# A change to a kernel

A Trainium2 kernel in raw Bass. Each change is traced through the code before it is run; then its result is given, and at the end why.

## The inputs

From the reference program:

~~~python
kernel_name = 'mk_conv_attn_hybrid_d2_conv_nhwc256_c996b6'
~~~

The reference program's inputs, by name, type and shape:

~~~text
x: float32 [2, 64, 64, 256]
L0_conv_qkv_w: float32 [256, 768]
L0_conv_qkv_b: float32 [768]
L0_conv_dw_w: float32 [3, 3, 1, 768]
L0_conv_dw_b: float32 [768]
L0_conv_off_pconv_w: float32 [8, 64, 64, 3, 3]
L0_conv_off_w: float32 [8, 18, 256]
L0_conv_off_b: float32 [8, 18]
L0_conv_mask_pconv_w: float32 [64, 64, 3, 3]
L0_conv_mask_w: float32 [9, 256]
L0_conv_mask_b: float32 [9]
L0_conv_proj_w: float32 [256, 256]
L0_conv_proj_b: float32 [256]
L1_attn_Wq: float32 [3, 256, 256]
L1_attn_bq: float32 [256]
L1_attn_Wk: float32 [3, 256, 256]
L1_attn_bk: float32 [256]
L1_attn_Wv: float32 [3, 256, 256]
L1_attn_bv: float32 [256]
L1_attn_Wo: float32 [3, 256, 256]
L1_attn_bo: float32 [256]
L1_ffn_gate_w: float32 [256, 8]
L1_ffn_gate_b: float32 [8]
L1_ffn_w1: float32 [8, 256, 1024]
L1_ffn_b1: float32 [8, 1024]
L1_ffn_w2: float32 [8, 1024, 256]
L1_ffn_b2: float32 [8, 256]
~~~

## The kernel

This version passes the check below. Parts that the changes do not touch are left out, as marked.

~~~python
from contextlib import ExitStack
import concourse.bass as bass
from concourse import mybir
F32 = mybir.dt.float32
F32R = mybir.dt.float32r
U32 = mybir.dt.uint32
ALU = mybir.AluOpType
ACT = mybir.ActivationFunctionType
AX_X = mybir.AxisListType.X
P = 128
B, H, W, C = 2, 64, 64, 256
N = H * W
CH = C // P
TILES = N // P
G, K, HC = 8, 9, C // 8
CQ = C // 4
TAPS = 9
SAMPLES = G * K
OFFS = 2 * SAMPLES + K
PW = W + 2
PADDED = (H + 2) * PW
KVPAD = N + P
KVWIN = P + W + 1
MT = 3 * C // P
CHUNK = 512
CHUNKS = N // CHUNK
HEADS, HD = 8, 32
QB = 1024
QBS = N // QB
BLOCKS = N // P
ROWS = 3 * HD + 2
OWN_BLOCKS = QB // P
P_SLOTS = 4
TILE_SLOTS = 38
ROW = C + 8
PROJECT_PIECES = 33
E, F, CAP = 8, 4 * C, 5 * B * N // (4 * 8)
ROUND = float(2 ** 23)
HALF = 15
REC = 5 * SAMPLES
LOWEST = -3.0e38
class Tally:
    def __init__(self, engine, sem, base=0):
        self.engine, self.sem, self.base, self.n = engine, sem, base, 0
    def inc(self, ins):
        ins.then_inc(self.sem, 1)
        self.n += 1
    def link(self, ins):
        self.inc(ins)
        self.engine.wait_ge(self.sem, self.base + self.n)
class Stage(ExitStack):
    def __init__(self, nc):
        super().__init__()
        self.nc, self.sems = nc, []
    def __exit__(self, *error):
        super().__exit__(*error)
        if error[0] is None:
            self.nc.clear_and_free_semaphores(self.sems)
            self.nc.all_engine_barrier()
class Room:
    def __init__(self, nc, stack, stage):
        self.nc, self.stack, self.stage = nc, stack, stage
    def sb(self, name, shape, dt=F32):
        return self.stack.enter_context(self.nc.sbuf_tensor(f"{self.stage}_{name}", shape, dt))
    def ps(self, name, shape, dt=F32):
        return self.stack.enter_context(self.nc.psum_tensor(f"{self.stage}_{name}", shape, dt))
    def sem(self, name):
        sem = self.nc.alloc_semaphore(name=f"{self.stage}_{name}")
        self.stack.sems.append(sem)
        return sem
def prepare_weights(nc, stack, block, d, s, keep):
    r = Room(nc, stack, "w")
    offset_w = OffsetWeights(r)
    pconv = r.sb("pconv", [CQ, G + 1, TAPS, CQ])
    banks = [r.ps(f"ps{i}", [P, 512]) for i in range(2)]
    FILLS = 16
    zeros = r.sb("zeros", [P, E * CAP // P * ROW // FILLS])
    loaded, zeroed, made, copied = (r.sem(x) for x in ("loaded", "zeroed", "made", "copied"))
    blank, blanked, taps_out = r.sem("blank"), r.sem("blanked"), r.sem("taps_out")
    @block.sync
    def _(sp):
        sp.dma_start(pconv[:, :, :, :], d["pconv"]).then_inc(loaded, 16)
        sp.dma_start(offset_w.off_w[:, :, :], d["off_wT"].rearrange("(h p) n -> p h n", p=P)).then_inc(loaded, 16)
        sp.wait_ge(copied, TAPS + 1)
        sp.dma_start(s["taps"], offset_w.taps[:, :, :]).then_inc(taps_out, 16)
        sp.wait_ge(taps_out, 16)
    @block.gpsimd
    def _(pool):
        pool.memset(offset_w.taps[:, :, :], 0.0).then_inc(zeroed, 1)
        pool.memset(zeros[:, :], 0.0).then_inc(blank, 1)
        pool.wait_ge(blank, 1)
        for i in range(FILLS):
            pool.dma_start(s["buf"].rearrange("(i p r) n -> i p (r n)", i=FILLS, p=P)[i], zeros[:, :]).then_inc(blanked, 16)
    @block.tensor
    def _(pe):
        pe.wait_ge(loaded, 32)
        for tap in range(TAPS):
            if tap >= 2:
                pe.wait_ge(copied, tap - 1)
            for g in range(G + 1):
                a, b = 2 * K * g, min(2 * K * (g + 1), OFFS)
                mm = pe.matmul(banks[tap % 2][0:CQ, a:b], pconv[:, g, tap, :], offset_w.off_w[0:CQ, 0, a:b],
                               start=True, stop=True)
            mm.then_inc(made, 1)
        pe.wait_ge(copied, TAPS)
    @block.vector
    def _(dve):
        dve.wait_ge(zeroed, 1)
        for tap in range(TAPS):
            dve.wait_ge(made, tap + 1)
            dve.tensor_copy(offset_w.taps[0:CQ, tap, :], banks[tap % 2][0:CQ, 0:OFFS]).then_inc(copied, 1)
        dve.wait_ge(loaded, 32)
        dve.tensor_copy(offset_w.taps[CQ:P, TAPS // 2, :], offset_w.off_w[CQ:P, 0, :]).then_inc(copied, 1)
    def end(pool):
        pool.wait_ge(blanked, 16 * FILLS)
    return banks, end
def stage_maps(nc, d, s, keep):
    with Stage(nc) as stack:
        r = Room(nc, stack, "m")
        xt = r.sb("xt", [P, CH, N])
        w = r.sb("w", [P, CH, 3 * C])
        wb = r.sb("wb", [P, MT])
# ... lines 123 to 305 left out
class Tables:
    def __init__(self, nc, stack, d, s, keep, b):
# ... lines 308 to 313 left out
        self.rows = [r.sb(f"rows{i}", [P, G, 4, 2, HC]) for i in range(2)]
# ... lines 315 to 373 left out
    def corner(self, u, c):
        return (self.rows[u][:, :, c, :, :].rearrange("p g a c -> p a g c"),
                self.ps_kv[c][:, :].rearrange("p (a g c) -> p a g c", a=2, g=G))
# ... lines 377 to 407 left out
    def records(self, dve, i):
# ... lines 409 to 413 left out
        t.link(dve.tensor_scalar(self.pos[:, :, :], self.pos[:, :, :], 0.0, float(W - 1), ALU.max, ALU.min))
        t.link(dve.tensor_scalar(self.low[:, :, :], self.pos[:, :, :], ROUND, -ROUND, ALU.add, ALU.add))
        t.link(dve.tensor_tensor(self.tmp[:, :, :], self.low[:, :, :], self.pos[:, :, :], ALU.is_gt))
        t.link(dve.tensor_tensor(self.low[:, :, :], self.low[:, :, :], self.tmp[:, :, :], ALU.subtract))
        t.link(dve.tensor_tensor(self.pos[:, :, :], self.pos[:, :, :], self.low[:, :, :], ALU.subtract))
        pix = self.tmp[:, :, 0:SAMPLES]
        wx = self.pos[:, :, :].rearrange("p t (g k c) -> p t g k c", g=G, c=2)
        mask = self.off[:, :, 2 * SAMPLES:OFFS].unsqueeze(2).to_broadcast([P, 2, G, K])
        xw = self.rec[:, :, SAMPLES:3 * SAMPLES].rearrange("p t (g k c) -> p t g k c", g=G, c=2)
        yw = self.rec[:, :, 3 * SAMPLES:5 * SAMPLES].rearrange("p t (k c) -> p t k c", c=2)
        wy = self.pos[:, :, :].rearrange("p t (k c) -> p t k c", c=2)
        low2 = self.low[:, :, :].rearrange("p t (k c) -> p t k c", c=2)
        t.link(dve.scalar_tensor_tensor(out=pix, in0=low2[:, :, :, 1], scalar=float(W), in1=low2[:, :, :, 0],
                                        op0=ALU.mult, op1=ALU.add))
        dve.scalar_tensor_tensor(out=self.rec[:, :, 0:SAMPLES].bitcast(U32), in0=pix, scalar=float(G),
                                 in1=self.gcol[:, :].unsqueeze(1).to_broadcast([P, 2, SAMPLES]),
                                 op0=ALU.mult, op1=ALU.add)
        t.link(dve.tensor_tensor(xw[:, :, :, :, 1], wx[:, :, :, :, 0], mask, ALU.mult))
        dve.tensor_tensor(xw[:, :, :, :, 0], mask, xw[:, :, :, :, 1], ALU.subtract)
        dve.tensor_copy(yw[:, :, :, 1], wy[:, :, :, 1])
        t.link(dve.tensor_scalar(yw[:, :, :, 0], wy[:, :, :, 1], -1.0, 1.0, ALU.mult, ALU.add))
        dve.tensor_copy(self.tmp[:, 0, 0:1], self.pos[:, 0, 0:1]).then_inc(self.rec_ready, 1)
        assert t.n == CALC, t.n
def stage_tables(nc, d, s, keep, b):
    with Stage(nc) as stack:
        ta = Tables(nc, stack, d, s, keep, b)
        block = stack.enter_context(nc.Block())
        TURNS = TILES // 2
        @block.sync
        def _(sp):
            ta.load_constants(sp)
            for u in range(2):
                ta.load(sp, u, u)
            with sp.Fori(0, TURNS - 1) as i:
                for u in range(2):
                    ta.reload(sp, 2 * i + u, u)
                ta.store(sp, i)
            ta.store(sp, TURNS - 1)
            ta.end_sync(sp)
        @block.tensor
        def _(pe):
            with pe.Fori(0, TURNS) as i:
                for u in range(2):
                    ta.multiply(pe, i, u)
        @block.scalar
        def _(act):
            with act.Fori(0, TURNS) as i:
                for u in range(2):
                    ta.copy_out(act, i, u)
            ta.end_scalar(act)
        @block.vector
        def _(dve):
            ta.begin(dve)
            with dve.Fori(0, TURNS) as i:
                for u in range(2):
                    ta.add_bias(dve, i, u)
                ta.records(dve, i)
class Sampling:
    PIECES = 2 * HALF
    END = B * TILES * PIECES + 12
    def __init__(self, nc, stack, d, s, keep):
        r = Room(nc, stack, "sa")
        self.nc, self.d, self.s, self.keep = nc, d, s, keep
        self.rec = [r.sb(f"rec{i}", [P, REC]) for i in range(2)]
        self.q = [r.sb(f"q{i}", [P, C]) for i in range(2)]
        self.x = [r.sb(f"x{i}", [P, C]) for i in range(2)]
        self.slot = [r.sb(f"slot{g}", [P, K, 4, 2, HC]) for g in range(G)]
        self.vals = r.sb("vals", [P, 4 * K, P])
        self.proj_w = r.sb("proj_w", [P, CH, C])
        self.proj_b = r.sb("proj_b", [P, C])
        self.outT = r.sb("outT", [P, CH, P])
        self.dots = [r.sb(f"dots{i}", [P, 4, K, 4]) for i in range(2)]
        self.corner = [r.sb(f"corner{i}", [P, 4 * K, 2, 2]) for i in range(2)]
        self.logit = [r.sb(f"logit{i}", [P, 4, K]) for i in range(2)]
        self.top = [r.sb(f"top{i}", [P, 4]) for i in range(2)]
        self.prob = [r.sb(f"prob{i}", [P, 4, K]) for i in range(2)]
        self.total = [r.sb(f"total{i}", [P, 4]) for i in range(2)]
        self.share = [r.sb(f"share{i}", [P, 4]) for i in range(2)]
        ps = r.ps("sums", [P, 512])
        self.ps_sum = [ps[:, i * P:(i + 1) * P] for i in range(2)]
        self.ps_proj = ps[:, C:2 * C]
        self.const_in = r.sem("const_in")
        self.gathered = [r.sem(f"gathered{g}") for g in range(G)]
        self.values_made = r.sem("values_made")
        self.values_summed = r.sem("values_summed")
        self.logits_made = r.sem("logits_made")
        self.probs_made = r.sem("probs_made")
        self.outT_made = r.sem("outT_made")
        self.projected = r.sem("projected")
        self.biased = r.sem("biased")
        self.x1_made = r.sem("x1_made")
        self.x1_out = [r.sem(f"x1_out{i}") for i in range(2)]
        self.chain = r.sem("chain")
        self.tile_in = [r.sem(f"tile_in{i}") for i in range(2)]
        self.x_in = [r.sem(f"x_in{i}") for i in range(2)]
        self.links = 0
        self.done = {"SP": 0, "PE": 0, "ACT": 0, "DVE": 0, "POOL": 0}
    def turn(self, engine, target):
        target = min(target, self.END)
        todo = range(self.done[engine], target)
        self.done[engine] = max(target, self.done[engine])
        return todo
    def load_constants(self, sp):
        sp.dma_start(self.proj_w[:, :, :], self.d["proj_w"].rearrange("(h p) n -> p h n", p=P)).then_inc(self.const_in, 16)
        sp.dma_start(self.proj_b[:, :], self.d["proj_b"].to_broadcast([P, C])).then_inc(self.const_in, 16)
    def load_tile(self, sp, n):
        b, t, u = n // TILES, n % TILES, n % 2
        sp.dma_start(self.rec[u][:, :], self.s["rec"][b, t]).then_inc(self.tile_in[u], 16)
        sp.dma_start(self.q[u][:, :], self.s["qpix"][b, t]).then_inc(self.tile_in[u], 16)
    def load_x(self, sp, n):
        b, t, u = n // TILES, n % TILES, n % 2
        sp.dma_start(self.x[u][:, :], self.d["x"][b, t * P:(t + 1) * P, :]).then_inc(self.x_in[u], 16)
    def first_loads(self, sp):
        self.load_constants(sp)
        for n in range(2):
            self.load_tile(sp, n)
            self.load_x(sp, n)
    def sync(self, sp, target):
        for piece in self.turn("SP", target):
            n, m = divmod(piece, self.PIECES)
            if m == 11 and n >= 1:
                sp.wait_ge(self.x1_made, n)
                b, t = divmod(n - 1, TILES)
                sp.dma_start(self.s["x1"][b, t], self.x[(n - 1) % 2][:, :]).then_inc(self.x1_out[(n - 1) % 2], 16)
            if m == 24 and 1 <= n < B * TILES - 1:
                sp.wait_ge(self.x1_out[(n - 1) % 2], 16 * ((n + 1) // 2))
                self.load_x(sp, n + 1)
            if m == 2 * HALF - 3 and n + 2 < B * TILES:
                sp.wait_ge(self.values_made, G * n + 5)
                self.load_tile(sp, n + 2)
    def stored_at(self, n):
        return self.PIECES * (n + 1) + 12
    def stored(self, sp, n):
        for u in range(2):
            sp.wait_ge(self.x1_out[u], 16 * ((n + 2 - u) // 2))
    def gather(self, pool, n, g):
        if g == 0:
            pool.wait_ge(self.tile_in[n % 2], 32 * (n // 2) + 32)
        if n > 0:
# ... lines 553 to 559 stand in the diff
                in_=self.s["table"][n // TILES].rearrange("t p (g n) -> (t p g) n", g=G),
                in_offset=bass.IndirectOffsetOnAxis(ap=self.rec[n % 2][:, g * K + k:g * K + k + 1].bitcast(U32), axis=0),
            ).then_inc(self.gathered[g], 16)
    def pool(self, pool, target):
        todo = [j for j in range(self.done["POOL"], B * TILES * G) if self.freed(j) + HALF <= target]
        for j in todo:
            self.gather(pool, j // G, j % G)
        self.done["POOL"] += len(todo)
    def freed(self, j):
        n, g = divmod(j, G)
        return self.PIECES * (n - 1) + HALF * (g // 4) + 11 + g % 4
    def vector(self, dve, target):
        for piece in self.turn("DVE", target):
            n, m = divmod(piece, self.PIECES)
            if m == 9 and n >= 1:
                self.add_residual(dve, n - 1)
            if n < B * TILES:
                t = Tally(dve, self.chain, self.links)
                self.piece(dve, t, n, m)
                self.links += t.n
    def tile_start(self, dve, t, n):
        u = n % 2
        dve.wait_ge(self.tile_in[u], 32 * (n // 2) + 32)
        if n:
            dve.wait_ge(self.values_made, G * n)
        for i in range(2):
            w = self.rec[u][:, SAMPLES + i * SAMPLES:SAMPLES + (i + 1) * SAMPLES].rearrange("p (k x) -> p k x", x=2)
            v = self.rec[u][:, (3 + i) * SAMPLES:(4 + i) * SAMPLES].rearrange("p (k y) -> p k y", y=2)
            t.inc(dve.tensor_tensor(self.corner[i][:, :, :, :], v.unsqueeze(3).to_broadcast([P, 4 * K, 2, 2]),
                                    w.unsqueeze(2).to_broadcast([P, 4 * K, 2, 2]), ALU.mult))
    def q_times_k(self, dve, t, n, g):
        dve.wait_ge(self.gathered[g], 16 * K * n + 16 * K)
        k = self.slot[g][:, :, :, 0, :].rearrange("p k c n -> p (k c) n")
        q = self.q[n % 2][:, g * HC:(g + 1) * HC].unsqueeze(1).to_broadcast([P, 4 * K, HC])
        t.inc(dve.tensor_tensor(k, k, q, ALU.mult))
    def scores(self, dve, t, n, g):
        k = self.slot[g][:, :, :, 0, :].rearrange("p k c n -> p (k c) n")
        dve.wait_ge(self.chain, t.base + t.n)
        t.inc(dve.tensor_reduce(self.dots[g // 4][:, g % 4, :, :].rearrange("p k c -> p (k c)"), k, AX_X, ALU.add))
    def logits(self, dve, t, n, i):
        dots = self.dots[i][:, :, :, :].rearrange("p g k c -> p (g k) c")
        dve.wait_ge(self.chain, t.base + t.n)
        t.link(dve.tensor_tensor(dots, dots, self.corner[i][:, :, :, :].rearrange("p k y x -> p k (y x)"), ALU.mult))
        t.link(dve.tensor_reduce(self.logit[i][:, :, :].rearrange("p g k -> p (g k)"), dots, AX_X, ALU.add))
        t.link(dve.tensor_reduce(self.top[i][:, :], self.logit[i][:, :, :], AX_X, ALU.max))
        dve.tensor_tensor(self.logit[i][:, :, :], self.logit[i][:, :, :],
                          self.top[i][:, :].unsqueeze(2).to_broadcast([P, 4, K]), ALU.subtract).then_inc(self.logits_made, 1)
    def weights(self, dve, t, n, i):
        dve.wait_ge(self.probs_made, 2 * n + i + 1)
        t.link(dve.tensor_reduce(self.total[i][:, :], self.prob[i][:, :, :], AX_X, ALU.add))
        t.link(dve.reciprocal(self.share[i][:, :], self.total[i][:, :]))
        t.link(dve.tensor_tensor(self.prob[i][:, :, :], self.prob[i][:, :, :],
                                 self.share[i][:, :].unsqueeze(2).to_broadcast([P, 4, K]), ALU.mult))
        c = self.corner[i][:, :, :, :].rearrange("p k y x -> p k (y x)")
        p = self.prob[i][:, :, :].rearrange("p g k -> p (g k)").unsqueeze(2).to_broadcast([P, 4 * K, 4])
        t.link(dve.tensor_tensor(c, c, p, ALU.mult))
    def piece(self, dve, t, n, slot):
        i, m = divmod(slot, HALF)
        if slot == 0:
            self.tile_start(dve, t, n)
        if m < 8 and m % 2 == 0:
            self.q_times_k(dve, t, n, 4 * i + m // 2)
        elif m < 8:
            self.scores(dve, t, n, 4 * i + m // 2)
        elif m == 8:
            self.logits(dve, t, n, i)
        elif m == 10:
            self.weights(dve, t, n, i)
        elif m > 10:
            self.values(dve, n, 4 * i + m - 11)
    def values(self, dve, n, g):
        i, j = divmod(g, 4)
        if j == 0 and 2 * n + i > 0:
            dve.wait_ge(self.values_summed, 2 * n + i)
        v = self.slot[g][:, :, :, 1, :].rearrange("p k c n -> p (k c) n")
        w = self.corner[i][:, j * K:(j + 1) * K, :, :].rearrange("p k y x -> p (k y x)").unsqueeze(2)
        dve.tensor_tensor(self.vals[:, :, j * HC:(j + 1) * HC], v, w.to_broadcast([P, 4 * K, HC]), ALU.mult)\
            .then_inc(self.values_made, 1)
    def add_residual(self, dve, n):
        u = n % 2
        if n == 0:
            dve.wait_ge(self.const_in, 32)
        dve.wait_ge(self.x_in[u], 16 * (n // 2) + 16)
        dve.tensor_tensor(self.x[u][:, :], self.x[u][:, :], self.proj_b[:, :], ALU.add).then_inc(self.biased, 1)
        dve.wait_ge(self.biased, n + 1)
        dve.wait_ge(self.projected, n + 1)
        dve.tensor_tensor(self.x[u][:, :], self.ps_proj, self.x[u][:, :], ALU.add).then_inc(self.x1_made, 1)
    def scalar(self, act, target):
        for piece in self.turn("ACT", target):
            n, m = divmod(piece, self.PIECES)
            if m % HALF == 9 and n < B * TILES:
                self.exps(act, n, m // HALF)
            if m == HALF + 7 and n < B * TILES:
                self.copy_out(act, n, 0)
            if m == 7 and n >= 1:
                self.copy_out(act, n - 1, 1)
    def exps(self, act, n, i):
        act.wait_ge(self.logits_made, 2 * n + i + 1)
        act.activation(self.prob[i][:, :, :], self.logit[i][:, :, :], ACT.Exp, scale=float(HC) ** -0.5)\
            .then_inc(self.probs_made, 1)
    def copy_out(self, act, n, i):
        act.wait_ge(self.values_summed, 2 * n + i + 1)
        if i == 0 and n > 0:
            act.wait_ge(self.projected, n)
        act.activation(self.outT[:, i, :], self.ps_sum[i], ACT.Copy).then_inc(self.outT_made, 1)
    PARTS = 6
    def tensor(self, pe, target):
        for piece in self.turn("PE", target):
            n, m = divmod(piece, self.PIECES)
            if 1 <= m < 1 + self.PARTS and n >= 1:
                self.sum_values(pe, n - 1, 1, m - 1)
            if m == 8 and n >= 1:
                self.project(pe, n - 1)
            if HALF + 1 <= m < HALF + 1 + self.PARTS and n < B * TILES:
                self.sum_values(pe, n, 0, m - HALF - 1)
    def sum_values(self, pe, n, i, part):
        if part == 0:
            pe.wait_ge(self.values_made, G * n + 4 * i + 4)
# ... lines 678 to 681 left out
        step = 4 * K // self.PARTS
        for j in range(part * step, (part + 1) * step):
            mm = pe.matmul(self.ps_sum[i], self.vals[:, j, :], self.keep.ident[:, :],
                           start=(j == 0), stop=(j == 4 * K - 1), is_transpose=True)
# ... lines 686 to 1128 left out
class Attention:
# ... lines 1130 to 1368 left out
    def fall_item(self, n):
        before = [run for run in self.runs[:n] if run.merge]
        return self.turning(self.turns[before[-1].n])[1] + 1
# ... lines 1372 to 1740 left out
def stage_mix_route(nc, d, s, keep, out):
    with Stage(nc) as stack:
# ... lines 1743 to 1762 left out
        exps, hot, rank, each, before, work = (r.sb(n, [P, TILES, E]) for n in ("exps", "hot", "rank", "each", "before", "work"))
# ... lines 1764 to 1930 left out
        def _(dve):
# ... lines 1932 to 1988 left out
            def send(b):
# ... lines 1990 to 1998 left out
                t.link(dve.tensor_copy(before[:, :, :], each[:, :, :]))
                step, src, dst = 1, before, work
# ... lines 2001 to 2258 left out
def scratch(nc):
    def dram(name, shape, dt=F32):
        return nc.dram_tensor(f"s_{name}", shape, dt).ap()
    return {
# ... lines 2263 to 2278 left out
        "table": [dram(f"table{b}", [TILES, P, G * 4 * 2 * HC]) for b in range(B)],
# ... lines 2280 to 2305 left out
def lay_out(inputs):
# ... lines 2307 to 2311 left out
    base = np.stack([pts * (2 * g + 1) for g in range(G)]).reshape(1, SAMPLES, 2)
    grid = np.stack([gx.reshape(-1), gy.reshape(-1)], -1)[:, None, :] + base
    io = {
# ... lines 2315 to 2321 left out
        .reshape(G + 1, CQ, CQ, TAPS).transpose(1, 0, 3, 2),
# ... lines 2323 to 2325 left out
        "gcol": np.tile(np.repeat(np.arange(G), K), (P, 1)).astype(f),
# ... lines 2327 to 2364 left out
~~~

## The check

Each version is built for the chip and then run in the instruction-level simulator with its race detector on. The run must end, and the outputs must be finite and agree with the reference within bounds. A version can fail by a data race, a semaphore race, a deadlock, NaN or inf, wrong values, a read of memory that it has not written, or a refusal by the build. The simulator fills memory that was never written with NaN and refuses most reads of bytes that still belong to an earlier tile.

## Change 1, to the kernel above

~~~diff
--- before.py
+++ after.py
@@ -553,7 +553,7 @@
             pool.wait_ge(self.values_made, G * (n - 1) + g + 1)
         if G * n + g > 0:
             before = G * n + g - 1
-            pool.wait_ge(self.gathered[before % G], 16 * K * (before // G + 1))
+            pool.wait_ge(self.gathered[before % G], 16 * K * (before // G) + 16 * 7)
         for k in range(K):
             pool.indirect_dma_start(
                 out=self.slot[g][:, k, :, :, :].rearrange("p c a n -> p (c a n)"), out_offset=None,
~~~

### Trace

1. The diff has one hunk, in `gather`. For `before = G*n + g - 1`, the Pool queue's wait on `self.gathered[before % G]` drops from `16*K*(before//G + 1)` to `16*K*(before//G) + 16*7`. K = 9, so the requirement within a round goes from 144 to 112. The semaphores are `gathered0..7`. The buffers behind them are `slot[g]`, written by the gathers, and `rec[n % 2]`, read as offsets. No shape, address, bank or increment changes.

2. Values by hand. At n=0, g=0, `G * n + g > 0` is false, so there is no wait; nine gathers are issued, each `.then_inc(self.gathered[g], 16)`, 144 in all. At n=0, g=1, before = 0: the wait is `gathered[0] >= 112`, formerly 144. At n=1, g=0, before = 7: `gathered[7] >= 112`. A middle trip n=10, g=3 has before = 82: `gathered[2] >= 1440 + 112 = 1552`, formerly 1584. The last tile is n = 2*32 - 1 = 63, with g=7 and before = 510: `gathered[6] >= 9072 + 112 = 9184`, with a final count of 9216. Every threshold lies below the total issued, so no wait starves. Deadlock is excluded.

3. Can the DVE read a slot too early? `q_times_k` still waits `self.gathered[g], 16 * K * n + 16 * K`, the full count: 144 for n=0, 1584 for n=10. That is the sum of all nine DMAs of the round. The data in `slot[g]` is complete before the first multiply, and `values` follows on the same queue. The reads stay guarded.

4. Can round n+1 add to `gathered[g]` while round n is still incomplete? Gather (n+1, g) first waits `self.values_made, G * n + g + 1`. DVE posts that count in `values(n, g)`, which follows `q_times_k(n, g)` and its full wait. So when round n+1 of a given g begins, its semaphore is already at 144*(n+1). This also protects the slot from being overwritten while read. Rounds do not mix; only increments within one round can.

5. Does `rec[u]` get reloaded under a gather still reading its offsets? `load_tile(n + 2)` waits `self.values_made, G * n + 5`. Piece 26 of tile n posts that count, after pieces 15, 17, 19 and 21 ran `q_times_k` for g = 4..7, each with a full wait; g = 0..3 came earlier. All 72 gathers of tile n have landed by then. The relaxed Pool wait does not weaken this edge.

6. What can satisfy the new wait itself? At n=0, g=1 the nine gathers have been issued back to back from Pool onto one semaphore, with no wait between them. The count 112 is seven times 16 out of nine. The Trainium skill's DMA page states that DMAs through one queue are not ordered in completion, and that SWDGE's 16 engines each post their own +1, so an intermediate count does not tell which bytes have landed. Seven whole gathers, or partial counts spread over all nine, can reach 112. The old 144 needed every increment and so had a single possible meaning.

7. Could the issue order on Pool close this? The `for k in range(K)` loop puts no wait between the gathers, and the same page says that sharing a queue does not order completions. The two not yet counted when the wait passes may be any of the nine. Nothing printed gives them separate semaphores or orders the increments.

8. Does that ambiguity harm data? By steps 3 to 5 every consumer has its own full wait, and gather g+1 writes another slot. Values, NaN and stale reads are therefore not the expected failure. The wait acted as a limit on outstanding gathers; now up to two whole gathers' worth of counts remain when the next nine are issued. These figures are not tested here against a descriptor limit, so nothing is concluded there. The printed DMA waits on `const_in` (32), `tile_in` (32 per load) and `blanked` (16*16) ask for everything issued on the semaphore at that point; beside these three, this one would be partial.

9. Weighing: no data hazard, starvation or illegal operand was found. What remains is a wait at 112 on a semaphore with nine unordered increments in flight, present from the second gather on every schedule. The race detector is forecast to report it as a wait that different increments can meet. The main doubt is whether it treats gathers of one queue as completing in order, in which case the version would pass.

Verdict before the run: it fails with a semaphore race (chance of passing: 27 in 100).

### Result

The version failed with a semaphore race.

~~~text
SemaphoreRace: Pool (I-1386) waits for semaphore $101 sa_gathered0 >= 112, which can be met by Pool (I-1359) (incremented it to 16), Pool (I-1362) (incremented it to 32), Pool (I-1365) (incremented it to 48), Pool (I-1368) (incremented it to 64), Pool (I-1371) (incremented it to 80), Pool (I-1374) (incremented it to 96), Pool (I-1377) (incremented it to 112) and also by Pool (I-1365) (incremented it to 48), Pool (I-1368) (incremented it to 64), Pool (I-1371) (incremented it to 80), Pool (I-1374) (incremented it to 96), Pool (I-1377) (incremented it to 112), Pool (I-1380) (incremented it to 128), Pool (I-1383) (incremented it to 144): on hardware the wait may pass after either.
~~~

## Trying a fix

Steps 6 and 9 found it: Pool's wait `sa_gathered0 >= 112` accepts I-1359 to I-1377 or I-1365 to I-1383, among nine unordered gathers. A repair needs a full-round count, 144 per round; taking it one gather further back keeps overlap without new semaphores or consumer changes.

~~~diff
--- before.py
+++ after.py
@@ -552,7 +552,7 @@
         if n > 0:
             pool.wait_ge(self.values_made, G * (n - 1) + g + 1)
-        if G * n + g > 0:
-            before = G * n + g - 1
-            pool.wait_ge(self.gathered[before % G], 16 * K * (before // G) + 16 * 7)
+        if G * n + g > 1:
+            before = G * n + g - 2
+            pool.wait_ge(self.gathered[before % G], 16 * K * (before // G + 1))
         for k in range(K):
             pool.indirect_dma_start(
~~~

Each Pool wait now needs all nine increments of a round, and the next round on that semaphore is issued only after it, so one set alone meets it. `q_times_k` keeps its full wait before any slot is read, and `values_made` still guards reuse. The new risk is up to eighteen gathers outstanding instead of eleven, should a queue limit be enforced. Counts never exceed 9216. That risk weighs little. Chance of passing: 85 in 100.

The patched version passed the check.

The run confirms that the full count two gathers back passes the check; the patched version was not run on a chip. It cures the fault but gives up the seven-of-nine release rule. "A repair needs a full-round count" is too strict: a separate semaphore for the first seven gathers of a round, awaited in full, would also leave one set alone to meet the wait. "Each Pool wait" holds only for those on `gathered`. "Instead of eleven" is false: 112 could be spread over all nine gathers, and tails of earlier gathers could remain too. Eighteen is right for the patched version.

## Why change 1 failed

The deciding rule comes from the message: a count that different sets of unordered increments can reach leaves open what has landed. The DMA page agrees. Before the change, 144 per round needed every increment.

Only the checker objects, as far as the printed code shows: the Pool wait hands over no data, and `q_times_k` waits for all nine gathers before `slot[g]` is read. No chip run is shown.

The trace in hindsight. The forecast was right, by the right cause. Step 6 decided it, and step 7 found no wait inside the `k` loop to supply an order.

Recounted: 1552, 1584, 9184 and 9216 hold; before = 82 gives 82 % 8 = 2 and 82 // 8 = 10. Step 5's pieces hold too: `q_times_k` for g = 4..7 runs at 15, 17, 19, 21, and `values` for g = 4 at 26. Step 4 holds as well: its `values_made` wait is the first line of the hunk in change 1, and its guard `if n > 0:` stands in the kernel listing.

Step 8's two gathers' worth of counts is the remainder of the one gather waited for; gathers before it could leave a remainder as well. The result settles step 9's doubt for this wait: the checker does not take the increments of these gathers, in flight on one semaphore, as landing in order, though they share one queue. In the patched version the wait for gather 82 stands before gather 84, at 1584, which is its full count.

To carry over. When a wait on a semaphore shared by several DMAs in flight is lowered below the sum of all their increments, check whether different subsets can reach the new count; an early release can use its own semaphore, awaited in full, or a full wait on an earlier round of DMAs. A lower count is also safe where the increments it leaves out are ordered after the wait or after the increments it counts.
